# Shifted-patch tokens, gated linear attention and a top-2 mixture of experts

A Trainium2 kernel in raw Bass, and a series of changes to it. Each change is traced through the code, then its result is given.

The kernel builds 36 image-patch tokens, joins them with text tokens into 164 positions, and works through 11 chunks of 16 positions, the last with 4. In each chunk ACT and DVE normalise, PE forms scores, outputs and updates to a running state in PSUM banks, DVE picks two experts per token, and Pool scatters rows into the DRAM table disp. SP then loads 90 expert slots, PE, ACT and DVE run the gated expert layers with buffers that alternate by parity, and SP stores the results to ydram. Pool gathers two rows per token and DVE combines them into the output. Each engine runs its own printed program, and semaphores alone order the engines, while Steps counts the completions of DVE's own marked instructions on s_dve.

## The inputs

The reference program's inputs, by name, type and shape:

~~~text
x: float32 [32, 3, 96, 96]
txt: float32 [32, 128, 192]
L0_tok_ln_gamma: float32 [3840]
L0_tok_ln_beta: float32 [3840]
L0_tok_W: float32 [192, 3840]
L0_tok_b: float32 [192]
L0_attn_w_key: float32 [512, 192]
L0_attn_w_value: float32 [512, 192]
L0_attn_w_query: float32 [512, 192]
L0_attn_w_gate: float32 [8, 192]
L0_attn_w_out: float32 [192, 512]
L0_ffn_norm_w: float32 [192]
L0_ffn_router_w: float32 [8, 192]
L0_ffn_gate_w: float32 [8, 384, 192]
L0_ffn_up_w: float32 [8, 384, 192]
L0_ffn_down_w: float32 [8, 192, 384]
~~~

## The kernel

This version passes the check below. Parts that the changes do not touch are left out, as marked.

~~~python
from contextlib import ExitStack
import concourse.bass as bass
from concourse import mybir
ALU = mybir.AluOpType
ACT = mybir.ActivationFunctionType
AX = mybir.AxisListType
F32 = mybir.dt.float32
BF16 = mybir.dt.bfloat16
I32 = mybir.dt.int32
U32 = mybir.dt.uint32
P = 128
B = 32
D = 192
DH = 96
GRID = 6
NPATCH = GRID * GRID
CH = 3
PARTS = 5
PFEAT = 16 * 16 * PARTS * CH
SEQ = 164
TQ = 4
TILES = SEQ // TQ
PTILES = NPATCH // TQ
CHUNK = 16
CT_TILES = CHUNK // TQ
CHUNKS = -(-SEQ // CHUNK)
NH = 8
DK = 64
SPAD = CHUNKS * CHUNK
NE = 8
DE = 384
FC = DE // P
REGION = TILES * P + P
SLOTS = TILES * 2 + NE
LN_EPS = 1e-5
RMS_EPS = 1e-6
DECAY = 0.95
WRITE = 0.1
C_KEY, C_TOK = 0, CHUNKS
C_MASK = C_TOK + TILES
C_STAT = C_MASK + CHUNK
C_EXP = C_STAT + 24
C_SLOT = C_EXP + NE
C_ALL = C_SLOT + SLOTS
class Steps:
    def __init__(self, eng, sem):
        self.eng, self.sem, self.base, self.n = eng, sem, 0, 0
    def mark(self, ins):
        self.n += 1
        return ins.then_inc(self.sem, 1)
    def wait(self):
        self.eng.wait_ge(self.sem, self.base + self.n)
    def wait_apart(self):
        self.wait()
        self.eng.nop(nofuse=True)
    def link(self, ins):
        self.mark(ins)
        self.wait()
    def enter(self, trip, per_trip):
        self.start, self.per = self.base + self.n, per_trip
        self.base, self.n = trip * per_trip + self.start, 0
    def leave(self, trips):
        assert self.n == self.per, (self.n, self.per)
        self.base, self.n = self.start + trips * self.per, 0
def build(nc, x, txt, gamma, beta, W, bias, w_key, w_value, w_query, w_gate, w_out,
          norm_w, router_w, gate_w, up_w, down_w, consts, out):
    with ExitStack() as ctx:
# ... lines 68 to 70 left out
        def at(name, shape, dt, offset):
            return nc.alloc_sbuf_tensor_at(name, shape, dt, offset=offset)
        def room(nbytes):
            a = top[0]
            top[0] = a + nbytes + (-nbytes) % 32
            assert top[0] <= nc.sbuf_usable_end, (name_of, top[0])
            return a
        name_of = "sbuf"
        def sb(name, shape, dt=F32):
            n = 4 if dt != BF16 else 2
            for s in shape[1:]:
                n *= s
            return at(name, shape, dt, room(n))
        def sem(name):
            return ctx.enter_context(nc.semaphore(name))
# ... lines 86 to 140 left out
        g8 = sb("g8", [NH, SPAD])
        kgate = sb("kgate", [P, CHUNKS])
        stats = sb("stats", [P, 4, 6])
        mv = sb("mv", [P, 4, 2])
        sc = sb("sc", [P, 32])
# ... lines 146 to 154 left out
        rankf = sb("rankf", [P, TILES * 2])
        r_small = room(4 * 1024)
        xn = [at(f"xn{j}", [P, D], F32, r_small + 768 * j) for j in range(4)]
        vb = at("vb", [DH, 2, 2, P], F32, r_small)
        oh = sb("oh", [P, 64])
        ohm = sb("ohm", [P, 64])
        eb = sb("eb", [P, 4, 8], BF16)
        ecum = sb("ecum", [P, 5, 8], BF16)
        posf = sb("posf", [P, 8])
        posu = [sb(f"posu{p}", [P, 8], U32) for p in range(2)]
        arow = sb("arow", [P, D])
        crow = sb("crow", [P, D])
        xf = [[at(f"xf{p}_{j}", [P, D], F32, r_img + 43008 + 768 * (4 * p + j)) for j in range(4)] for p in range(2)]
        h2 = [at(f"h2_{j}", [P, D], F32, r_img + 768 * j) for j in range(4)]
        x0 = [at(f"x0_{j}", [P, D], F32, r_img + 4096 + 768 * j) for j in range(2)]
        x0n = [at(f"x0n_{j}", [P, D], F32, r_img + 6144 + 768 * j) for j in range(2)]
        x0T = at("x0T", [DH, 2, SPAD], F32, r_img + 8192)
        zrow = at("zrow", [P, D], F32, r_small + 3072)
        tmp = [at(f"tmp{i}", [P, D], F32, r_small + 768 * i) for i in range(2)]
        top_small, top[0] = top[0], r_act + 14336
        tab = sb("tab", [P, 2, SLOTS], I32)
        tabf = at("tabf", [P, SLOTS, NE], F32, r_tail)
        slotf = sb("slotf", [P, 3, SLOTS])
        ct = sb("ct", [P, 8, NE])
        cti = sb("cti", [P, 2, NE], I32)
        wts = sb("wts", [P, TILES * 2])
        esum = sb("esum", [P, TILES])
        ypos = sb("ypos", [P, TILES * 2])
        yposu = sb("yposu", [P, TILES * 2], U32)
        assert top[0] <= r_act + 2 * 2 * SPAD * NH * 4
        top[0] = top_small
        ygi = [sb(f"ygi{i}", [P, 2], U32) for i in range(4)]
        ypj = at("ypj", [P, TILES * 2, NE], F32, r_tail + 4096)
        print("sbuf left", nc.sbuf_usable_end - top[0])
        disp = nc.dram_tensor("disp", [(NE + 1) * REGION, D], F32, kind="Internal").ap()
        ydram = nc.dram_tensor("ydram", [SLOTS * P, D], F32, kind="Internal").ap()
        bank = [ctx.enter_context(nc.psum_tensor(f"bank{i}", [P, 512], F32)) for i in range(8)]
# ... lines 192 to 196 left out
        s_dve, s_act = sem("dve_steps"), sem("act_steps")
        s_cons = sem("pool_constants")
        s_pg, s_eg = sem("product_mm"), sem("product_out")
        s_wprep, s_vb, s_row, s_rowout = sem("patch_weights_ready"), sem("row_lhs"), sem("row_mm"), sem("row_out")
# ... lines 201 to 203 left out
        s_pat, s_patout, s_pv, s_psd = sem("patch_mm"), sem("patch_read"), sem("patch_var"), sem("patch_std")
        s_ptok = sem("patch_tokens")
        s_v0, s_sd0, s_x0n, s_x0t, s_x0T = (sem(n) for n in ("var0", "std0", "x0_norm", "x0T_mm", "x0T_out"))
        s_kv, s_kvout, s_vvout, s_g8, s_g8out, s_kg, s_kgr = (sem(n) for n in (
            "kv_mm", "keys_out", "vals_out", "gate_mm", "gate_out", "gate_spread", "gate_ready"))
        s_v1, s_sd1, s_r1, s_xn = sem("var1"), sem("std1"), sem("rstd1"), sem("xn_ready")
        s_t, s_xT = sem("xT_mm"), sem("xT_out")
        s_kc, s_sc, s_sm = sem("keys_copied"), sem("scores_mm"), sem("scores_masked")
        s_rt, s_ar, s_cr = sem("rows_mm"), sem("key_rows"), sem("value_rows")
        s_o, s_h2, s_nu, s_ns = sem("attn_mm"), sem("h2_ready"), sem("state_mm"), sem("state_ready")
        s_v2, s_sd2, s_s2, s_xf = sem("var2"), sem("std2"), sem("rstd2"), sem("xf_ready")
        s_t2, s_xfT, s_lg, s_e, s_pf, s_pos = (sem(n) for n in (
            "xfT_mm", "xfT_out", "logits_mm", "onehots", "prefix_mm", "positions"))
        s_scat = [[sem(f"scattered{p}_{j}") for j in range(4)] for p in range(2)]
        s_et, s_eout = sem("expertT_mm"), [sem("expertT_out_dve"), sem("expertT_out_act")]
        s_cread, s_tab, s_zf = sem("counts_mm"), sem("table"), sem("tail_zeroed")
        s_xs = [sem(f"xs_in{i}") for i in range(2)]
        s_ys = [sem(f"y_stored{i}") for i in range(2)]
        s_xst, s_xsT, s_gu, s_sg, s_hh = (sem(n) for n in ("xsT_mm", "xsT_out", "gate_up_mm", "silu", "hidden"))
        s_ht, s_hhT, s_dn, s_y = (sem(n) for n in ("hiddenT_mm", "hiddenT_out", "down_mm", "y_ready"))
        s_exp, s_w, s_yp = sem("softmax_exp"), sem("weights_ready"), sem("y_positions")
        s_ygi = sem("gather_index")
        s_yg = [sem(f"gathered{i}") for i in range(4)]
        s_fin = sem("final_ready")
        s_out = [sem(f"out_stored{i}") for i in range(4)]
        txt_q = txt.rearrange("b (n q) d -> q b n d", q=TQ)
        out_t = out.rearrange("b s d -> s b d")
        hres3 = hres.rearrange("p (n d) -> p n d", d=D)
        block = ctx.enter_context(nc.Block())
        def part_of(dr, s):
            return (1 if s == 0 else 3) if dr <= 0 else (4 if s == 0 else 2)
# ... lines 235 to 253 left out
        def _(sp):
# ... lines 255 to 278 left out
            for m in range(2):
                sp.dma_start(raw_d[:, m], down_w[:, DH * m:DH * m + DH].rearrange("e p f -> p e f")).then_inc(s_rawd, 16)
            sp.wait_ge(s_tab, 1)
            for e in range(NE):
                n = sp.value_load(cti[0:1, 1, e:e + 1], min_val=0, max_val=TILES * P)
                sp.dma_start(disp[bass.ds(n + e * REGION, P), :], zrow[:]).then_inc(s_zf, 16)
            sp.dma_start(disp[NE * REGION:NE * REGION + P, :], zrow[:]).then_inc(s_zf, 16)
            sp.wait_ge(s_zf, 16 * (NE + 1))
            for p in range(2):
                for j in range(4):
                    n = len([c for c in range(p, CHUNKS, 2) if 4 * c + j < TILES])
                    sp.wait_ge(s_scat[p][j], 32 * n)
            def load_slot(s, b, first=False):
                if not first:
                    sp.wait_ge(s_xst, s - 1)
                row = sp.value_load(tab[0:1, 0, bass.ds(s, 1)], min_val=0, max_val=NE * REGION)
                sp.dma_start(xs[b][:], disp[bass.ds(row, P), :]).then_inc(s_xs[b], 16)
            def store_slot(s, b):
                sp.wait_ge(s_y, s + 1)
                sp.dma_start(ydram[bass.ds(s * P, P), :], ysb[b][:]).then_inc(s_ys[b], 16)
            sp.wait_ge(s_kc, CHUNKS)
            load_slot(0, 0, True)
            load_slot(1, 1, True)
# ... lines 302 to 307 left out
            def store_out(n, j):
                sp.wait_ge(s_fin, n + 1)
                sp.dma_start(out_t[bass.ds(n * TQ, TQ)], ofin[j][:]).then_inc(s_out[j], 16)
            with sp.Fori(0, TILES // 4) as i:
                for j in range(4):
                    store_out(4 * i + j, j)
            store_out(TILES - 1, 0)
            for j in range(4):
                sp.wait_ge(s_out[j], 16 * len(range(j, TILES, 4)))
        @block.scalar
        def _(act):
# ... lines 319 to 342 left out
            def squares(p):
                i, j = p // 3, p % 3
                nc.scalar.activation(sqjunk[:], img[:, :, 16 * i:16 * i + 32, 16 * j:16 * j + 32], ACT.Square,
                                     accum_out=sc[:, p:p + 1]).then_inc(s_sq, 1)
                act.wait_ge(s_sq, 2 * p + 1)
                nc.scalar.activation(sqjunk[:, :, 0:16, 0:16], img[:, :, 16 * i + 8:16 * i + 24, 16 * j + 8:16 * j + 24],
                                     ACT.Square, accum_out=sc[:, 9 + p:10 + p]).then_inc(s_sq, 1)
                act.wait_ge(s_sq, 2 * p + 2)
# ... lines 351 to 356 left out
            nc.scalar.activation(sd2[:, 0:2], sd2[:, 16:18], ACT.Sqrt).then_inc(s_sd0, 1)
            act.wait_ge(s_x0t, 1)
            nc.scalar.copy(x0T[:, :, NPATCH:SEQ], bank[0][0:DH, 0:256].rearrange("p (m s) -> p m s", m=2)).then_inc(s_x0T, 1)
            act.wait_ge(s_g8, 1)
            nc.scalar.activation(g8[:].rearrange("h (s c) -> h s c", s=CHUNK),
                                 bank[2][0:NH, 0:SPAD].rearrange("h (c s) -> h s c", s=CHUNK), ACT.Sigmoid).then_inc(s_g8out, 1)
            act.wait_ge(s_g8out, 1)
            for h in range(NH):
                act.dma_start(kgate[CHUNK * h:CHUNK * h + CHUNK, :],
                              g8[h:h + 1, :].rearrange("h (s c) -> h s c", s=CHUNK)).then_inc(s_kg, 16)
            for h in range(NH):
                act.wait_ge(s_kv, 2 * h + 1)
                nc.scalar.copy(keysT[:, :, :, CHUNK * h:CHUNK * h + CHUNK],
                               bank[4 + h % 2][0:DH, 0:2 * SPAD].rearrange("p (m c s) -> p m c s", m=2, s=CHUNK)
                               ).then_inc(s_kvout, 1)
            act.wait_ge(s_ns, 1)
            def ln1(c, nt):
                act.wait_ge(s_v1, c + 1)
                nc.scalar.activation(sc[:, 4:4 + nt], sc[:, 0:nt], ACT.Sqrt).then_inc(s_sd1, 1)
                act.wait_ge(s_r1, c + 1)
                for j in range(nt):
                    nc.scalar.activation(xn[j][:], hres[:, bass.ds((4 * c + j) * D, D)], ACT.Identity,
                                         scale=sc[:, 8 + j:9 + j], bias=sc[:, 12 + j:13 + j]).then_inc(s_xn, 1)
            def xT_out(c, nt):
                for k in range(-(-nt // 2)):
                    act.wait_ge(s_t, 2 * c + k + 1)
                    w = P * min(2, nt - 2 * k)
                    nc.scalar.copy(xT[:, :, 256 * k:256 * k + w],
                                   bank[1 + k][0:DH, :].rearrange("p (m s) -> p m s", m=2)[:, :, 0:w]).then_inc(s_xT, 1)
            def xfT_out(c, nt):
                for k in range(-(-nt // 2)):
                    act.wait_ge(s_t2, 2 * c + k + 1)
                    w = P * min(2, nt - 2 * k)
                    nc.scalar.copy(xfT[:, :, 256 * k:256 * k + w],
                                   bank[1 + k][0:DH, :].rearrange("p (m s) -> p m s", m=2)[:, :, 0:w]).then_inc(s_xfT, 1)
            def ln2(c, par, uses, nt):
                act.wait_ge(s_v2, c + 1)
                nc.scalar.activation(sd2[:, 8:16], sd2[:, 0:8], ACT.Sqrt).then_inc(s_sd2, 1)
                act.wait_ge(s_s2, c + 1)
                for j in range(nt):
                    if uses is not None:
                        act.wait_ge(s_scat[par][j], 32 * uses)
                    nc.scalar.activation(xf[par][j][:], h2[j][:], ACT.Identity,
                                         scale=sd2[:, 24 + j:25 + j], bias=sd2[:, 28 + j:29 + j]).then_inc(s_xf, 1)
            def chunk(c, par, uses, nt, prev, nxt):
                act.wait_ge(s_rt, c + 1)
                nc.scalar.activation(crow[:], bank[7][:, D:2 * D], ACT.Copy, scale=kgate[:, bass.ds(c, 1)]).then_inc(s_cr, 1)
                nc.scalar.copy(arow[:], bank[7][:, 0:D]).then_inc(s_ar, 1)
                if prev:
                    xfT_out(c - 1, prev)
                if nxt:
                    ln1(c + 1, nxt)
                    xT_out(c + 1, nxt)
                ln2(c, par, uses, nt)
            ln1(0, 4)
            xT_out(0, 4)
            chunk(0, 0, None, 4, 0, 4)
            with act.Fori(0, 4) as i:
                chunk(2 * i + 1, 1, i, 4, 4, 4)
                chunk(2 * i + 2, 0, i + 1, 4, 4, 4)
            chunk(9, 1, 4, 4, 4, 1)
# ... lines 418 to 422 left out
            def silu(s, b):
                act.wait_ge(s_gu, s + 1)
                nc.scalar.activation(sg[b][:], bank[2 * b][:, 0:DE], ACT.Silu).then_inc(s_sg, 1)
            def hidden_out(s, b):
                act.wait_ge(s_ht, s + 1)
                nc.scalar.copy(hhT[b][:], bank[4][:, 0:DE].rearrange("p (c t) -> p c t", c=FC)).then_inc(s_hhT, 1)
# ... lines 429 to 437 left out
        def _(pool):
            pool.memset(ident[:], 0.0).then_inc(s_pool, 1)
            pool.memset(onesb[:], 1.0).then_inc(s_pool, 1)
            pool.memset(ltri[:], 1.0).then_inc(s_pool, 1)
            pool.wait_ge(s_pool, 3)
            pool.affine_select(out=ident[:], in_=ident[:], compare_op=ALU.not_equal, fill=1.0, base=0,
                               pattern=[[-1, P]], channel_multiplier=1)
            pool.affine_select(out=ltri[:], in_=ltri[:], compare_op=ALU.is_gt, fill=0.0, base=0,
                               pattern=[[1, P]], channel_multiplier=-1).then_inc(s_cons, 1)
            pool.wait_ge(s_img, 16 * 12)
            pool.wait_ge(s_border, 1)
            for r in range(8):
                if r >= 2:
                    pool.wait_ge(s_it, 4 * (r - 1))
                for c in range(CH):
                    ins = pool.tensor_copy(strip[r % 2][:, c].rearrange("p m (y x) -> p m y x", y=8),
                                           img[:, c, 8 * r:8 * r + 8, :].rearrange("p y (m x) -> p m y x", m=4))
                ins.then_inc(s_strip, 1)
            def keys(c, first=False):
                if not first:
                    pool.wait_ge(s_sc, c)
                    pool.wait_ge(s_rt, c)
                if first:
                    pool.wait_ge(s_kvout, NH)
                    pool.wait_ge(s_vvout, NH)
                for k, t in enumerate((keysT, valsT)):
                    ins = pool.tensor_copy(kc[:, 2 * k:2 * k + 2, :],
                                           t[:].rearrange("p m c s -> p m (c s)")[:, :, bass.ds(c * P, P)])
                ins.then_inc(s_kc, 1)
            def scatter(c, par, nt):
                pool.wait_ge(s_pos, c + 1)
                for j in range(nt):
                    pool.wait_ge(s_xf, 4 * c + j + 1)
                    pool.nop(nofuse=True)
                    for k in range(2):
                        pool.indirect_dma_start(disp, bass.IndirectOffsetOnAxis(
                            ap=posu[par][:, 2 * j + k:2 * j + k + 1], axis=0), xf[par][j][:], None
                            ).then_inc(s_scat[par][j], 16)
            keys(0, True)
            keys(1)
            with pool.Fori(0, 4) as i:
                keys(2 * i + 2)
                scatter(2 * i, 0, 4)
                keys(2 * i + 3)
                scatter(2 * i + 1, 1, 4)
            keys(10)
            scatter(8, 0, 4)
            scatter(9, 1, 4)
            scatter(10, 0, 1)
            for b in range(2):
                pool.wait_ge(s_ys[b], 16 * SLOTS // 2)
            def gather(n, j, reuse):
                pool.wait_ge(s_ygi, n + 1)
                if reuse is not None:
                    pool.wait_ge(s_fin, reuse)
                pool.nop(nofuse=True)
                for k in range(2):
                    pool.indirect_dma_start(yg[j][k][:], None, ydram, bass.IndirectOffsetOnAxis(
                        ap=ygi[j][:, k:k + 1], axis=0)).then_inc(s_yg[j], 16)
            for j in range(4):
                gather(j, j, None)
            with pool.Fori(1, TILES // 4) as i:
                for j in range(4):
                    gather(4 * i + j, j, 4 * i + j - 3)
            gather(TILES - 1, 0, TILES - 4)
        @block.tensor
        def _(pe):
            pe.wait_ge(s_cons, 1)
            pe.wait_ge(s_attw, 64)
            for k in range(4):
                for m in range(2):
# ... lines 509 to 512 left out
            for n in range(2 * NH):
# ... lines 514 to 516 left out
                for m in range(2):
                    ins = pe.matmul(bank[n % 2][0:DH, D * m:D * m + D], lhs[o:o + 64, h // 2, DH * m:DH * m + DH],
                                    rhs[o:o + 64, h // 2, :], start=True, stop=True)
                ins.then_inc(s_pg, 1)
            pe.wait_ge(s_wprep, 1)
# ... lines 522 to 540 left out
            def img_t(g):
                if g >= 2:
                    pe.wait_ge(s_itout, g - 1)
                r, m = g // 4, g % 4
                pe.wait_ge(s_strip, r + 1)
                for c in range(CH):
                    ins = pe.transpose(bank[3 + g % 2][:, P * c:P * c + P], strip[r % 2][:, c, m, :], ident[:])
                ins.then_inc(s_it, 1)
# ... lines 549 to 579 left out
            for n in range(2 * NH):
                h, src = n // 2, (gT, hT)[n % 2]
                if n >= 4:
                    pe.wait_ge((s_kvout, s_vvout)[n % 2], h - 1)
                for m in range(2):
                    for k in range(2):
# ... lines 586 to 588 left out
            def turn(tiles, nt, ready, c, done):
                for k in range(-(-nt // 2)):
                    pe.wait_ge(ready, 4 * c + min(2 * k + 2, nt))
                    for jj in range(min(2, nt - 2 * k)):
                        for m in range(2):
                            ins = pe.transpose(bank[1 + k][0:DH, 256 * m + P * jj:256 * m + P * jj + P],
                                               tiles[2 * k + jj][:, DH * m:DH * m + DH], ident[:])
                    ins.then_inc(done, 1)
            def route(c, par, nt):
                turn(xf[par], nt, s_xf, c, s_t2)
                for j in range(nt):
                    if j % 2 == 0:
                        pe.wait_ge(s_xfT, 2 * c + j // 2 + 1)
                    for m in range(2):
                        ins = pe.matmul(bank[3][:, 8 * j:8 * j + 8], xfT[:, m, P * j:P * j + P], rws[:, m, :],
                                        start=(m == 0), stop=(m == 1))
                ins.then_inc(s_lg, 1)
            def ranks(c, nt):
                pe.wait_ge(s_e, c + 1)
                w = 8 * nt
                pe.matmul(bank[3][:, 64:64 + w], ltri[:], eb[:, 0:nt, :], start=True, stop=False)
                pe.matmul(bank[3][:, 64:64 + w], onesb[:], ecum[:, 0:nt, :], start=False, stop=True).then_inc(s_pf, 1)
            def chunk(c, par, nt, prev, nxt, first=False):
                w = P * nt
                pe.wait_ge(s_kc, c + 1)
                pe.wait_ge(s_xT, 2 * c + (nt + 1) // 2)
                for m in range(2):
                    ins = pe.matmul(bank[0][:, 0:w], kc[:, m, :], xT[:, m, 0:w], start=(m == 0), stop=(m == 1))
                ins.then_inc(s_sc, 1)
                for k in range(4):
                    ins = pe.transpose(bank[7][:, DH * k:DH * k + DH], kc[:, k, :], ident[0:DH, 0:DH])
                ins.then_inc(s_rt, 1)
                if prev:
                    route(c - 1, 1 - par, prev)
                pe.wait_ge(s_sm, c + 1)
                pe.wait_ge(s_cr, c + 1)
                pe.wait_ge(s_ns, c + 1)
                for j in range(nt):
                    o = bank[5 + j // 2][:, D * (j % 2):D * (j % 2) + D]
                    for m in range(2):
                        pe.matmul(o, xT[:, m, P * j:P * j + P], nst[:, m, :], start=(m == 0), stop=False)
                    pe.matmul(o, sm[:, P * j:P * j + P], crow[:], start=False, stop=True).then_inc(s_o, 1)
                if prev:
                    ranks(c - 1, prev)
                pe.wait_ge(s_ar, c + 1)
                for m in range(2):
                    ins = pe.matmul(bank[4][0:DH, D * m:D * m + D], arow[:, DH * m:DH * m + DH], crow[:],
                                    start=True, stop=True)
                ins.then_inc(s_nu, 1)
                if nxt:
                    turn(xn, nxt, s_xn, c + 1, s_t)
            turn(xn, 4, s_xn, 0, s_t)
            chunk(0, 0, 4, 0, 4)
            with pe.Fori(0, 4) as i:
                chunk(2 * i + 1, 1, 4, 4, 4)
                chunk(2 * i + 2, 0, 4, 4, 4)
            chunk(9, 1, 4, 4, 1)
            chunk(10, 0, 1, 4, 0)
            route(10, 0, 1)
            ranks(10, 1)
            pe.wait_ge(s_pos, CHUNKS)
            pe.matmul(bank[3][:, 128:136], onesb[:], ecum[:, 4, :], start=True, stop=True).then_inc(s_cread, 1)
            pe.wait_ge(s_rawg, 32)
            pe.wait_ge(s_rawd, 32)
            pe.wait_ge(s_tab, 1)
            for n in range(44):
                if n >= 4:
                    pe.wait_ge(s_eout[n % 2], (n - 4) // 2 + 1)
                if n == 24:
                    for p in range(2):
                        for j in range(4):
                            pe.wait_ge(s_scat[p][j], 32 * len([c for c in range(p, CHUNKS, 2) if 4 * c + j < TILES]))
                b = bank[n % 4]
                if n < 32:
                    e, which, m = n // 4, n // 2 % 2, n % 2
                    for c in range(FC):
# ... lines 665 to 675 left out
            def turn_in(s, b, half=None):
                pe.wait_ge(s_xs[b], 16 * half)
                for m in range(2):
                    ins = pe.transpose(bank[5][0:DH, P * m:P * m + P], xs[b][:, DH * m:DH * m + DH], ident[:])
                ins.then_inc(s_xst, 1)
# ... lines 681 to 691 left out
            def turn_hidden(s, b, free=None):
                pe.wait_ge(s_hh, s + 1)
                if free is not None:
                    pe.wait_ge(s_hhT, free)
                for c in range(FC):
                    ins = pe.transpose(bank[4][:, P * c:P * c + P], hh[b][:, P * c:P * c + P], ident[:])
                ins.then_inc(s_ht, 1)
# ... lines 699 to 710 left out
            turn_in(1, 1, 1)
            with pe.Fori(0, SLOTS // 2 - 1) as i:
                for b in range(2):
                    gate_up(2 * i + 1 + b, 1 - b, 2 * i + b)
                    turn_hidden(2 * i + b, b, 2 * i + b)
                    turn_in(2 * i + 2 + b, b, i + 2)
                    down(2 * i + b, b, 2 * i + b)
            gate_up(SLOTS - 1, 1, SLOTS - 2)
            turn_hidden(SLOTS - 2, 0, SLOTS - 2)
            down(SLOTS - 2, 0, SLOTS - 2)
            turn_hidden(SLOTS - 1, 1, SLOTS - 1)
            down(SLOTS - 1, 1, SLOTS - 1)
        @block.vector
        def _(v):
            st = Steps(v, s_dve)
            for ih in range(2):
                v.memset(img[64 * ih:64 * ih + 64, :, 56 * ih:56 * ih + 8, :], 0.0)
                for jh in range(2):
                    a, r0 = 64 * ih + 32 * jh, 8 - 8 * ih
                    ins = v.memset(img[a:a + 32, :, r0:r0 + 56, 56 * jh:56 * jh + 8], 0.0)
            ins.then_inc(s_border, 1)
            v.wait_ge(s_wraw, 16)
            v.wait_ge(s_bet, 16)
            for m in range(2):
                st.link(v.tensor_tensor_reduce(junk[:], wraw[:, m, :], bet[:], 1.0, 0.0, ALU.mult, ALU.add,
                                               colsum[:, 1, m:m + 1]))
            v.wait_ge(s_gam, 16)
            for m in range(2):
                st.link(v.tensor_tensor_reduce(wraw[:, m, :], wraw[:, m, :], gam[:], 1.0, 0.0, ALU.mult, ALU.add,
                                               colsum[:, 0, m:m + 1]))
            for m in range(2):
# ... lines 742 to 749 left out
            st.mark(v.tensor_tensor(colsum[:, 1, :], colsum[:, 1, :], biasc[:], ALU.add))
            st.wait()
            v.memset(vb[:], 1.0).then_inc(s_wprep, 1)
            v.wait_ge(s_wprep, 1)
            for k in range(2):
                for m in range(2):
                    st.mark(v.tensor_scalar(vb[:, k, m, :], vb[:, k, m, :], colsum[:, k, m:m + 1], None, ALU.mult))
            st.wait()
            for m in range(2):
                st.mark(v.tensor_scalar(rws[:, m, :], rwT[:, m, :], nwc[:, m:m + 1], None, ALU.mult))
# ... lines 760 to 766 left out
            def img_out(g):
                v.wait_ge(s_it, g + 1)
                v.tensor_copy(imgT[:, g // 4, g % 4, :, :],
                              bank[3 + g % 2][:, 0:CH * P].rearrange("p (c t) -> p c t", c=CH)).then_inc(s_itout, 1)
# ... lines 771 to 806 left out
            rows = (P, NPATCH)
            st.mark(v.memset(zrow[:], 0.0))
            st.mark(v.memset(sd2[:], 1.0))
            for k in range(2):
                st.mark(v.bn_stats(stats[0:rows[k], k, :], x0[k][0:rows[k], :]))
            st.wait()
            for k in range(2):
                st.mark(v.bn_aggr(mv[0:rows[k], k, :], stats[0:rows[k], k, :]))
            st.wait()
            for k in range(2):
                ins = v.tensor_scalar(sd2[0:rows[k], 16 + k:17 + k], mv[0:rows[k], k, 1:2], LN_EPS, None, ALU.add)
            ins.then_inc(s_v0, 1)
            v.wait_ge(s_sd0, 1)
            st.link(v.reciprocal(sd2[:, 4:6], sd2[:, 0:2]))
            for k in range(2):
                v.tensor_scalar(x0n[k][0:rows[k], :], x0[k][0:rows[k], :], mv[0:rows[k], k, 0:1],
                                sd2[0:rows[k], 4 + k:5 + k], ALU.subtract, ALU.mult).then_inc(s_x0n, 1)
            v.wait_ge(s_x0t, 1)
            for m in range(2):
                ins = v.tensor_copy(x0T[:, m, 0:NPATCH].rearrange("p (n q) -> p q n", q=TQ),
                                    bank[1][0:DH, P * m:P * m + NPATCH].rearrange("p (q n) -> p q n", q=TQ))
            ins.then_inc(s_x0T, 1)
            for h in range(NH):
                v.wait_ge(s_kv, 2 * h + 2)
                v.tensor_copy(valsT[:, :, :, CHUNK * h:CHUNK * h + CHUNK],
                              bank[6 + h % 2][0:DH, 0:2 * SPAD].rearrange("p (m c s) -> p m c s", m=2, s=CHUNK)
                              ).then_inc(s_vvout, 1)
            v.wait_ge(s_kg, 16 * NH)
            st.mark(v.tensor_tensor(kgate[:], kgate[:], cst[:, C_KEY:C_KEY + CHUNKS], ALU.mult))
            v.memset(nst[:], 0.0).then_inc(s_ns, 1)
            v.wait_ge(s_ns, 1)
            def ln1(c, nt, first=False):
                for j in range(nt):
                    st.mark(v.bn_stats(stats[:, j, :], hres[:, bass.ds((4 * c + j) * D, D)]))
                st.wait_apart()
                for j in range(nt):
                    st.mark(v.bn_aggr(mv[:, j, :], stats[:, j, :]))
                st.wait()
                v.tensor_scalar(sc[:, 0:nt], mv[:, 0:nt, 1], LN_EPS, None, ALU.add).then_inc(s_v1, 1)
                v.wait_ge(s_sd1, c + 1)
                if not first:
                    v.wait_ge(s_t, 2 * c)
                st.link(v.reciprocal(sc[:, 8:8 + nt], sc[:, 4:4 + nt]))
                st.mark(v.tensor_scalar(sc[:, 16:16 + nt], sc[:, 8:8 + nt], 1.0, None, ALU.add))
                v.scalar_tensor_tensor(out=sc[:, 12:12 + nt], in0=mv[:, 0:nt, 0], scalar=-1.0, in1=sc[:, 8:8 + nt],
                                       op0=ALU.mult, op1=ALU.mult).then_inc(s_r1, 1)
                v.wait_ge(s_r1, c + 1)
                for j in range(nt):
                    t = hres[:, bass.ds((4 * c + j) * D, D)]
                    v.wait_ge(s_xn, 4 * c + j + 1)
                    st.mark(v.tensor_scalar(t, t, sc[:, 16 + j:17 + j], sc[:, 12 + j:13 + j], ALU.mult, ALU.add))
            def attend(c, nt, first=False):
                w = P * nt
                v.wait_ge(s_sc, c + 1)
                v.tensor_tensor(sm[:, 0:w].rearrange("p (t b) -> p t b", b=B),
                                bank[0][:, 0:w].rearrange("p (t b) -> p t b", b=B),
                                cst[:, C_MASK:C_MASK + TQ * nt].unsqueeze(2).to_broadcast([P, TQ * nt, B]),
                                ALU.mult).then_inc(s_sm, 1)
            def picks(c, par, nt):
                v.wait_ge(s_lg, c + 1)
                v.nop(nofuse=True)
                for j in range(nt):
                    st.mark(v.max(t8[:, j, :], bank[3][:, 8 * j:8 * j + 8]))
                st.wait_apart()
                for j in range(nt):
                    st.mark(v.max_index(i8[:, j, :], t8[:, j, :], bank[3][:, 8 * j:8 * j + 8]))
                st.mark(v.tensor_copy(top8[:, bass.ds(c * 32, 8 * nt)], t8[:, 0:nt, :].rearrange("p j e -> p (j e)")))
                st.wait()
                fi = idxf[:, bass.ds(c * 8, 2 * nt)]
                st.link(v.tensor_copy(fi.rearrange("p (j k) -> p j k", k=2), i8[:, 0:nt, 0:2]))
                ohv = oh[:, 0:16 * nt]
                st.link(v.tensor_tensor(ohv.rearrange("p (a e) -> p a e", e=NE),
                                        cst[:, C_EXP:C_EXP + NE].unsqueeze(1).to_broadcast([P, 2 * nt, NE]),
                                        fi.unsqueeze(2).to_broadcast([P, 2 * nt, NE]), ALU.is_equal))
                o4 = ohv.rearrange("p (j k e) -> p j k e", k=2, e=NE)
                st.link(v.tensor_tensor(eb[:, 0:nt, :], o4[:, :, 0, :], o4[:, :, 1, :], ALU.add))
                for j in range(nt - 1):
                    st.link(v.tensor_tensor(ecum[:, j + 1, :], ecum[:, j, :], eb[:, j, :], ALU.add))
                v.tensor_tensor(ecum[:, 4, :], ecum[:, nt - 1, :], eb[:, nt - 1, :], ALU.add).then_inc(s_e, 1)
            def places(c, par, nt, wait_e=None):
                v.wait_ge(s_pf, c + 1)
                v.wait_ge(s_e, c + 1)
                st.mark(v.tensor_copy(ecum[:, 0, :], ecum[:, 4, :]))
                fi = idxf[:, bass.ds(c * 8, 2 * nt)]
                rk = rankf[:, bass.ds(c * 8, 2 * nt)]
                st.link(v.tensor_tensor(ohm[:, 0:16 * nt].rearrange("p (j k e) -> p j k e", k=2, e=NE),
                                        oh[:, 0:16 * nt].rearrange("p (j k e) -> p j k e", k=2, e=NE),
                                        bank[3][:, 64:64 + 8 * nt].rearrange("p (j e) -> p j e", e=NE).unsqueeze(2)
                                        .to_broadcast([P, nt, 2, NE]), ALU.mult))
                st.link(v.tensor_reduce(rk, ohm[:, 0:16 * nt].rearrange("p (a e) -> p a e", e=NE), AX.X, ALU.add))
                st.link(v.scalar_tensor_tensor(out=posf[:, 0:2 * nt], in0=fi, scalar=float(REGION), in1=rk,
                                               op0=ALU.mult, op1=ALU.add))
                v.tensor_copy(posu[par][:, 0:2 * nt], posf[:, 0:2 * nt]).then_inc(s_pos, 1)
            def residual(c, nt):
                for j in range(nt):
                    v.wait_ge(s_o, 4 * c + min(j // 2 * 2 + 2, nt))
                    v.scalar_tensor_tensor(out=h2[j][:], in0=bank[5 + j // 2][:, D * (j % 2):D * (j % 2) + D],
                                           scalar=cst[:, bass.ds(4 * c + (j + C_TOK), 1)],
                                           in1=hres[:, bass.ds((4 * c + j) * D, D)], op0=ALU.mult, op1=ALU.add
                                           ).then_inc(s_h2, 1)
            def state(c):
                v.wait_ge(s_nu, c + 1)
                v.tensor_tensor(nst[:], nst[:], bank[4][0:DH, 0:384].rearrange("p (m d) -> p m d", m=2),
                                ALU.add).then_inc(s_ns, 1)
            def ln2(c, nt):
                v.wait_ge(s_h2, 4 * c + nt)
# ... lines 913 to 915 left out
                for j in range(nt):
                    st.mark(v.bn_aggr(mv2[:, j, :], stats2[:, j, :]))
                st.wait()
                st.link(v.tensor_scalar(sd2[:, 0:nt], mv2[:, 0:nt, 1], LN_EPS, None, ALU.add))
                st.link(v.reciprocal(sd2[:, 32:32 + nt], sd2[:, 0:nt]))
# ... lines 921 to 933 left out
                v.wait_ge(s_xf, 4 * c + nt)
                st.wait()
            def chunk(c, par, nt, prev, nxt):
                attend(c, nt)
                if prev:
                    picks(c - 1, 1 - par, prev)
                residual(c, nt)
                if prev:
                    places(c - 1, 1 - par, prev)
                state(c)
                if nxt:
                    ln1(c + 1, nxt)
                ln2(c, nt)
            v.wait_ge(s_txt, 64)
            v.wait_ge(s_x0, 16 * 5)
            ln1(0, 4, True)
            chunk(0, 0, 4, 0, 4)
            with v.Fori(0, 4) as i:
                st.enter(i, 2 * STEPS_PER_CHUNK)
                chunk(2 * i + 1, 1, 4, 4, 4)
                chunk(2 * i + 2, 0, 4, 4, 4)
            st.leave(4)
            chunk(9, 1, 4, 4, 1)
            chunk(10, 0, 1, 4, 0)
            picks(10, 0, 1)
            places(10, 0, 1)
            v.wait_ge(s_cread, 1)
            cnt, til, cum, fst, one = (ct[:, k, :] for k in range(5))
            st.mark(v.memset(one, 1.0))
            st.mark(v.tensor_scalar(cnt, bank[3][:, 128:136], float(P - 1), None, ALU.add))
            st.link(v.tensor_copy(cti[:, 1, :], bank[3][:, 128:136]))
            st.link(v.tensor_copy(cti[:, 0, :], cnt))
            st.link(v.tensor_scalar(cti[:, 0, :], cti[:, 0, :], 7, None, ALU.arith_shift_right))
            st.link(v.tensor_copy(til, cti[:, 0, :]))
            st.link(v.tensor_tensor_scan(cum, one, til, 0.0, ALU.mult, ALU.add))
            st.link(v.tensor_tensor(fst, cum, til, ALU.subtract))
            sl = cst[:, C_SLOT:C_SLOT + SLOTS]
            past = tabf[:]
            st.link(v.tensor_tensor(past, sl.unsqueeze(2).to_broadcast([P, SLOTS, NE]),
                                    cum.unsqueeze(1).to_broadcast([P, SLOTS, NE]), ALU.is_ge))
            st.link(v.tensor_reduce(slotf[:, 0, :], past, AX.X, ALU.add))
# ... lines 975 to 981 left out
            st.mark(v.tensor_copy(tab[:, 0, :], slotf[:, 1, :]))
            v.tensor_copy(tab[:, 1, :], slotf[:, 0, :]).then_inc(s_tab, 1)
            st.wait()
            t3 = top8[:].rearrange("p (n e) -> p n e", e=8)
            st.link(v.tensor_copy(esum[:], t3[:, :, 0]))
# ... lines 987 to 1001 left out
            def turn_out(s, b):
                v.wait_ge(s_xst, s + 1)
                v.tensor_copy(xsT[b][:], bank[5][0:DH, 0:256].rearrange("p (m t) -> p m t", m=2)).then_inc(s_xsT, 1)
            def hidden(s, b):
                v.wait_ge(s_sg, s + 1)
                v.tensor_tensor(hh[b][:], sg[b][:], bank[2 * b + 1][:, 0:DE], ALU.mult).then_inc(s_hh, 1)
            def y_out(s, b, stored=None):
                v.wait_ge(s_dn, s + 1)
                if stored is not None:
                    v.wait_ge(s_ys[b], stored)
                v.tensor_copy(ysb[b][:], bank[6 + b][:, 0:D]).then_inc(s_y, 1)
            turn_out(0, 0)
# ... lines 1014 to 1023 left out
            def index(n, j):
                v.tensor_copy(ygi[j][:], yposu[:, bass.ds(2 * n, 2)]).then_inc(s_ygi, 1)
            def combine(n, j, k, stored):
                v.wait_ge(s_yg[j], 32 * k)
                v.scalar_tensor_tensor(out=oacc[j][:], in0=yg[j][0][:], scalar=wts[:, bass.ds(2 * n, 1)],
                                       in1=hres[:, bass.ds(n * D, D)], op0=ALU.mult, op1=ALU.add).then_inc(s_h2, 1)
                v.wait_ge(s_h2, TILES + 1 + n)
                if stored is not None:
                    v.wait_ge(s_out[j], stored)
                v.scalar_tensor_tensor(out=ofin[j][:], in0=yg[j][1][:], scalar=wts[:, bass.ds(2 * n + 1, 1)],
                                       in1=oacc[j][:], op0=ALU.mult, op1=ALU.add).then_inc(s_fin, 1)
# ... lines 1035 to 1045 left out
STEPS_PER_CHUNK = 52
_INS = ['x', 'txt', 'L0_tok_ln_gamma', 'L0_tok_ln_beta', 'L0_tok_W', 'L0_tok_b', 'L0_attn_w_key', 'L0_attn_w_value',
# ... lines 1048 to 1067 left out
def kernel(**inputs):
# ... lines 1069 to 1073 left out
    for name in _INS:
        a = np.ascontiguousarray(inputs[name])
        arrays[f"in_{name}"] = a
        args.append(nc.dram_tensor(f"in_{name}", a.shape, mybir.dt.from_np(a.dtype), kind="ExternalInput").ap())
    arrays["in_consts"] = shape_constants()
    args.append(nc.dram_tensor("in_consts", (P, C_ALL), F32, kind="ExternalInput").ap())
    args.append(nc.dram_tensor("out_0", (B, SEQ, D), F32, kind="ExternalOutput").ap())
# ... lines 1081 to 1084 left out
~~~

## The check

Each version is built for the chip and then run in the instruction-level simulator with its race detector on. The run must end, and the outputs must be finite and agree with the reference within bounds. A version can fail by a data race (a PSUM bank conflict among them), a semaphore race, a deadlock, NaN or inf, wrong values, a read of memory that it has not written, or a refusal by the build. The simulator fills memory that was never written with NaN and refuses most reads of bytes that still belong to an earlier tile.

## Change 1, to the kernel above

~~~diff
--- before.py
+++ after.py
@@ -216,7 +216,7 @@
             "xfT_mm", "xfT_out", "logits_mm", "onehots", "prefix_mm", "positions"))
         s_scat = [[sem(f"scattered{p}_{j}") for j in range(4)] for p in range(2)]
         s_et, s_eout = sem("expertT_mm"), [sem("expertT_out_dve"), sem("expertT_out_act")]
-        s_cread, s_tab, s_zf = sem("counts_mm"), sem("table"), sem("tail_zeroed")
+        s_cnt, s_cread, s_tab, s_tabr, s_zf = sem("counts_mm"), sem("counts_read"), sem("table"), sem("table_read"), sem("tail_zeroed")
         s_xs = [sem(f"xs_in{i}") for i in range(2)]
         s_ys = [sem(f"y_stored{i}") for i in range(2)]
         s_xst, s_xsT, s_gu, s_sg, s_hh = (sem(n) for n in ("xsT_mm", "xsT_out", "gate_up_mm", "silu", "hidden"))
@@ -369,7 +369,6 @@
                 nc.scalar.copy(keysT[:, :, :, CHUNK * h:CHUNK * h + CHUNK],
                                bank[4 + h % 2][0:DH, 0:2 * SPAD].rearrange("p (m c s) -> p m c s", m=2, s=CHUNK)
                                ).then_inc(s_kvout, 1)
-            act.wait_ge(s_ns, 1)
             def ln1(c, nt):
                 act.wait_ge(s_v1, c + 1)
                 nc.scalar.activation(sc[:, 4:4 + nt], sc[:, 0:nt], ACT.Sqrt).then_inc(s_sd1, 1)
~~~

The change adds semaphores s_cnt and s_tabr, renames the one held by s_cread, and removes ACT's wait on s_ns ahead of its ln1. Two things are to be checked: whether each increment of s_cread still pairs with its wait and the added semaphores can be allocated, and whether DVE's multiply into kgate is complete before ACT scales crow by it.

The new line lists five names and five `sem(...)` calls in the same order, so `s_cread` now holds "counts_read". Both sides use the variable: PE's counts matmul carries `.then_inc(s_cread, 1)`, and DVE runs `v.wait_ge(s_cread, 1)`. One increment meets one wait for 1. The printed declarations made 92 semaphores and now make 94, and the Trainium skill's architecture page gives 256 per NeuronCore. The first place holds.

DVE waits for `s_kg` at `16 * NH`, then multiplies into kgate under `st.mark`. Its `ln1(0, 4, True)` marks four bn_stats and calls `st.wait_apart()`, which waits until `s_dve` reaches `base + n`. That sum counts the kgate multiply. Only afterwards does the tensor_scalar run that raises `s_v1`.

ACT runs `ln1(0, 4)` ahead of `chunk(0, 0, None, 4, 0, 4)`, and its first line is `act.wait_ge(s_v1, c + 1)` with c = 0. ACT is a strict FIFO, so the activation into crow comes after that wait. The multiply is complete by then, without the wait on `s_ns`. DVE also passes its own `v.wait_ge(s_ns, 1)` before it raises `s_v1`, so whatever the removed wait kept ahead of ACT's ln1 is still ahead of it.

Verdict: it passes the check.

Result: the version passed the check.

## Change 2, to the kernel above

~~~diff
--- before.py
+++ after.py
@@ -369,7 +369,6 @@
                 nc.scalar.copy(keysT[:, :, :, CHUNK * h:CHUNK * h + CHUNK],
                                bank[4 + h % 2][0:DH, 0:2 * SPAD].rearrange("p (m c s) -> p m c s", m=2, s=CHUNK)
                                ).then_inc(s_kvout, 1)
-            act.wait_ge(s_ns, 1)
             def ln1(c, nt):
                 act.wait_ge(s_v1, c + 1)
                 nc.scalar.activation(sc[:, 4:4 + nt], sc[:, 0:nt], ACT.Sqrt).then_inc(s_sd1, 1)
~~~

The change removes ACT's wait on s_ns between its keysT copies and its first ln1. Two things are to be checked: whether the remaining waits order DVE's multiply into kgate before ACT's first use of kgate as the scale for crow, and whether s_v1 and s_r1 keep ACT's first ln1 writes to sc and xn behind every earlier use of those bytes.

DVE's order is the wait on `s_kg`, the marked multiply into kgate, `v.memset(nst[:], 0.0).then_inc(s_ns, 1)`, `v.wait_ge(s_ns, 1)`, then `ln1(0, 4, True)`. There `st.wait_apart()` waits for every marked step, the multiply included, before the tensor_scalar that raises `s_v1`. ACT's `ln1(0, 4)` opens with `act.wait_ge(s_v1, c + 1)`, and crow is scaled later, in `chunk(0, 0, None, 4, 0, 4)`. The multiply is complete before ACT reads kgate.

The first write to sc in ACT's first ln1, columns 4 to 7, follows the `s_v1` wait. Its four writes to xn follow `act.wait_ge(s_r1, c + 1)`. These xn tiles cover 3072 bytes from r_small, of which vb holds the first 2048 and tmp the first 1536, while zrow starts at 3072.

Since DVE passes its own `v.wait_ge(s_ns, 1)` before it raises `s_v1`, a value of 1 in `s_v1` implies 1 in `s_ns`. The `s_v1` wait is ACT's first instruction after the removed line. Every use that the removed wait kept ahead of these writes is still ahead of them.

Verdict: it passes the check.

Result: the version passed the check.

## Change 3, to the kernel above

~~~diff
--- before.py
+++ after.py
@@ -723,6 +723,8 @@
         @block.vector
         def _(v):
             st = Steps(v, s_dve)
+            for k in s_ys + s_out:
+                v.sem_inc(k, 16)
             for ih in range(2):
                 v.memset(img[64 * ih:64 * ih + 64, :, 56 * ih:56 * ih + 8, :], 0.0)
                 for jh in range(2):
@@ -948,11 +950,13 @@
             v.wait_ge(s_x0, 16 * 5)
             ln1(0, 4, True)
             chunk(0, 0, 4, 0, 4)
-            with v.Fori(0, 4) as i:
+            chunk(1, 1, 4, 4, 4)
+            chunk(2, 0, 4, 4, 4)
+            with v.Fori(0, 3) as i:
                 st.enter(i, 2 * STEPS_PER_CHUNK)
-                chunk(2 * i + 1, 1, 4, 4, 4)
-                chunk(2 * i + 2, 0, 4, 4, 4)
-            st.leave(4)
+                chunk(2 * i + 3, 1, 4, 4, 4)
+                chunk(2 * i + 4, 0, 4, 4, 4)
+            st.leave(3)
             chunk(9, 1, 4, 4, 1)
             chunk(10, 0, 1, 4, 0)
             picks(10, 0, 1)
~~~

The change has DVE add 16 to each semaphore of s_ys and s_out at its start, and moves two chunks out of DVE's loop, now three trips. Two things are to be checked: whether chunk indices and Steps counts still run in sequence through st.enter and st.leave, and whether each wait on s_ys and s_out still implies that the stores it guards have landed.

Chunks 1 and 2 now run before the loop, its trips 0 to 2 give chunks 3 to 8, and 9 and 10 follow. The moved chunks add 104 steps, which `enter` takes into `self.start`. Each trip counts 2 * 52, and `st.leave(3)` adds 312, so the sum is 416, as four trips gave. This place holds.

`store_slot` adds 16 to `s_ys[b]` per store, and `ysb[b]` is one buffer per parity. SLOTS is 90, so slot 89 is the 45th use of `ysb[1]`, after 44 stores. In `y_out` the guard is `v.wait_ge(s_ys[b], stored)`. In the kernel above, stored cannot exceed 16 * 44 = 704 there, because the 45th store waits for `s_y`, which this copy raises.

With 16 added at the start, the semaphore stands at 704 after 43 stores. The 44th, of slot 87, may still be reading `ysb[1]` when the copy of slot 89 overwrites it. Pool's wait for `16 * SLOTS // 2` = 720 is one store short too, but 704 is reached first.

Verdict: it fails with a data race.

Result: the version failed with a data race.

~~~text
RaceCondition: Single-core race (core 0)
WRITE(ysb1_88) without proper synchronization with prior op READ(ysb1_88) that updates y_stored1 to 720, but this WRITE only waited on y_stored1 >= 704. The prior op is SDMA packets on HWDGE queue of SP (qSPDynamicHW) engines 0,1,2,3,4,5,6,7,8,9,10,11,12,13,14,15 (#214 on engine 0).
Prior Instruction I-449 :  SP DMACopy out=[dt.float32@ydram_set:R[SP_tmp_447][[192, 128], [1, 192]], R64[SP_bcreg1_lo:SP_bcreg1_hi]] in=[dt.float32@ysb1_88_set:[[192, 128], [1, 192]], R64[SP_bcreg1_lo:SP_bcreg1_hi]] queue=qSPDynamicHW mode=Copy oob_is_err=True cce_op=AluOpType.bypass single_packet=False ant_dge_precooked=True  update:S[y_stored1]+=16
[cut]
~~~
